# A change to a kernel

A Trainium2 kernel in raw Bass. Each change is traced through the code before it is run; then its result is given, and at the end why.

## The inputs

From the reference program:

~~~python
kernel_name = 'mk_cond_resid_d2_seqx_r8_a7a738'
~~~

The reference program's inputs, by name, type and shape:

~~~text
x: float32 [32, 128, 128]
condB_tauraws: float32 [32]
cond_256: float32 [32, 32]
condB_bn2: float32 [32]
cond_1024: float32 [32, 128]
itok_Sx32_0_1023: int32 [128, 32]
condB_uprev: float32 [32]
mask_SxS_bk0: bool [128, 128]
mask_Sx32_bk1: bool [128, 32]
L0_cond_tau_ctx: float32 []
L0_cond_Wg: float32 [128, 256]
L0_cond_bg: float32 [128]
L0_cond_Wn1: float32 [32, 128]
L0_cond_bn1: float32 [32]
L0_cond_Wsoma: float32 [128, 128]
L0_cond_bsoma: float32 [128]
L0_cond_Wtemp: float32 [128, 128]
L0_cond_btemp: float32 [128]
L0_cond_Wout: float32 [128, 128]
L0_cond_gamma: float32 [128]
L0_cond_beta: float32 [128]
L1_cond_Wq: float32 [128, 128]
L1_cond_bq: float32 [128]
L1_cond_Wk: float32 [128, 128]
L1_cond_bk: float32 [128]
L1_cond_Wv: float32 [128, 128]
L1_cond_bv: float32 [128]
L1_cond_Wo: float32 [128, 128]
L1_cond_bo: float32 [128]
~~~

## The kernel

This version passes the check below. Parts that the changes do not touch are left out, as marked.

~~~python
from contextlib import ExitStack
import numpy as np
import concourse.bass as bass
from concourse import mybir
F32 = mybir.dt.float32
BF16 = mybir.dt.bfloat16
I32 = mybir.dt.int32
U8 = mybir.dt.uint8
ALU = mybir.AluOpType
ACT = mybir.ActivationFunctionType
AX_X = mybir.AxisListType.X
P = 128
B = 32
GB = 4
G = B // GB
W = GB * P
D = 32
Q = 8
NCH = P // Q
NJ = NCH * D // P
H = 16
DH = P // H
K_SPARSE = 32
TERMS_Q = (0, 1, 0, 2, 1, 0)
TERMS_K = (0, 0, 1, 0, 1, 2)
NT = len(TERMS_Q)
KR = NT * DH
SLOT = 64
NU = H // 2
NZ = H // 4
BIG = 1.0e30
NT_RING = 8
PT_RING = 8
SOLO = 12
VS = 8 * D + DH + DH
SCALE = float(1.0 / np.sqrt(np.float32(DH)))
WCOLS = ["wg_x", "wg_ctx", "wsoma", "wtemp", "wout", "wq", "wk", "wv", "wo"]
COLS = ["bg", "bsoma", "btemp", "bq", "bk", "bmod", "bn1", "tau4"]
C_WN1 = len(COLS)
C_BLEND = C_WN1 + D
C_COLS = C_BLEND + D
R_TAU = 4 * P
R_U = R_TAU + D + 1
R_END = R_U + B
C_LT, C_LTM = 0, P
C_A = 2 * P
C_AM = C_A + NCH * D
C_P = C_AM + NCH * D
C_PM = C_P + D
C_T = C_PM + D
C_K = C_T + Q
C_END = C_K + P
VEC_STEPS = ["neg_abs_tau", "neg_relu_tau", "gate_biases", "mod_bias", "q_bias", "k_bias"] + [f"wn2_row{b}" for b in range(GB)] + ["log_decay", "lt",
             "blend_max", "blend_negmax", "decay_arg", "blend_sum", "blend_recip", "blend_4", "half_bw", "decay_p",
             "decay_a", "w_lag", "w_a", "w_rest", "w_mid", "w_b2", "key_no", "w_out", "w_q", "ident_b", "minus_ident_b", "idx_f",
             "mask_f", "idx_plus", "idx_masked"] + [f"hot{j}" for j in range(K_SPARSE)] + ["not_prior", "lam", "use", "not_use",
             "dense_lam", "cnt_one", "cnt_none"]
ACT_STEPS = ["exp_tau", "softplus", "lt", "exp_blend", "decay_p", "apow", "decay_a", "exp_u", "w_b3", "w_a1", "w_a3"]
def vec(name):
    return VEC_STEPS.index(name) + 1
def scal(name):
    return ACT_STEPS.index(name) + 1
def build(nc, x, w, wn2, cols, rows, consts, ident_in, idx, masks, out):
    with ExitStack() as ctx:
        def sb(name, shape, dt=F32):
            return ctx.enter_context(nc.sbuf_tensor(name, shape, dt))
        def sem(name):
            return ctx.enter_context(nc.semaphore(name))
# ... lines 69 to 73 left out
        wn2_row = sb("wn2_row", [P, GB, P])
        cols_sb = sb("cols_sb", [P, C_COLS])
        col = {n: cols_sb[:, k:k + 1] for k, n in enumerate(COLS)}
        wn1 = cols_sb[:, C_WN1:C_WN1 + D]
        bl = cols_sb[:, C_BLEND:C_BLEND + D]
        rows_sb = sb("rows_sb", [P, R_END])
        gamma, beta, bo, bv = [rows_sb[:, k * P:k * P + P] for k in range(4)]
        lt = sb("lt", [P, P])
        decay_a = sb("decay_a", [P, NCH, D])
        decay_p = sb("decay_p", [P, D])
        half_bw = sb("half_bw", [P, P])
        lag_a = sb("lag_a", [P, Q, P], BF16)
        lag_b = sb("lag_b", [P, Q, P], BF16)
        mod_pa = [sb(f"mod_pa{u}", [P, W], BF16) for u in range(2)]
# ... lines 88 to 116 left out
        ARENA = 50 * W + P + 4 * DH
        arena = sb("arena", [P, ARENA])
        at = [0]
        def take(n):
            at[0] += n
            assert at[0] <= ARENA, at[0]
            return arena[:, at[0] - n:at[0]]
        xT, th, ctxT, thd, bh = [], [], [], [], []
# ... lines 125 to 142 left out
        xn = [take(W) for _ in range(2)]
# ... lines 144 to 148 left out
        def stack_at(n):
            return arena[:, n:n + NU * W // 2].bitcast(BF16).rearrange("p (n t) -> p n t", n=NU)
# ... lines 151 to 168 left out
        c_sb = mod_a[1][:, 0:C_END]
        assert C_END <= 4 * W
        pr = bh[1].rearrange("p j n -> p (j n)")
        nt = D + 2
        sp_a, sp_b, sp_c, sp_d, lna = [pr[:, 64 * k:64 * k + nt] for k in range(5)]
        bl_e, bl_m, bl_s, bl_r, bl_4 = pr[:, 320:352], pr[:, 352:353], pr[:, 353:354], pr[:, 354:355], pr[:, 384:512]
        exp_lt, exp_p, apow = pr[:, 640:768], pr[:, 768:800], pr[:, 800:808]
        arg_a = pr[:, 1024:1536]
        exp_a = pr[:, 1536:2048]
        tau34 = sb("tau34", [P, nt])
        weights = arena[:, weights_at:weights_at + 2 * Q * P]
        w_lag = weights[:, 0:Q * P].rearrange("p (q c) -> p q c", q=Q)
        w_rest = weights[:, Q * P:2 * Q * P].rearrange("p (q c) -> p q c", q=Q)
        ps = [ctx.enter_context(nc.psum_tensor(f"ps{u}", [P, 4, W], F32)) for u in range(2)]
        def bank(u, k):
            return ps[u][:, k, :]
        names = (
            "small_loaded wn2_loaded const_loaded x_loaded0 x_loaded1 w_loaded idx_loaded vec_step act_step blend_turned "
            "half_set xT_ps xT_ready ctx_ps ctx_ready wg_ps h1_ps soma_ps gate_tanh h1_ready soma_ready modT_ps "
            "modn_begun modn_ps modT_tanh gated_ready modT_ready modn_ready mod_part1 mod_rest_ready mod_part2 "
            "mod_part3 mod_part1b mod_a_ready gn_ps gn_ready lag_ps prod_ready lag_added state_ps bh_ready "
            "cross_ps cross_ready crossT_ps temporal_ready temp_ps temp_tanh mixed_ready out_ps aggr_begun "
            "stats_ready moments_ready vareps_ready rstd_ready centred xb_ready x1_ready x1b_ready "
            "x1T_ps x1T_ready q_ps k_ps v_ps part1_ready rest1_ps part2_ready rest2_ps part3_ready v_stored "
            "counts_ps table_loaded stack_loaded0 stack_loaded1 logits_begun score_ps negt_ready shifted probT_ps "
# ... lines 194 to 197 left out
        def at_start(i, m, before):
            return isinstance(i, int) and 2 * i + m < before
        def grp(i, m, k=1, c=0):
            return i * (2 * k) + (m * k + c)
        def group_cols(i, m):
            return bass.ds(i * (2 * W) + m * W, W)
        def group_rows(i, m):
            return bass.ds(i * (2 * GB) + m * GB, GB)
        def by_row(ap):
            return ap.rearrange("p (b c) -> p b c", b=GB)
        def each_row(ap):
            return ap.unsqueeze(1).broadcast_to([P, GB, P])
# ... lines 210 to 219 left out
        LAST = G // 2 - 1
        NB2 = 2 * GB
        def last_group(i, m):
            return isinstance(i, int) and 2 * i + m == G - 1
        def closing_bank(i, m, k):
            return bank(0 if last_group(i, m) else m % 2, k)
        def score_bank(c):
            return 2 * (c % 2) if c >= SOLO else 0
        def scores_in_front(c):
            return c if c <= SOLO else c - 1
        def over_octets(step):
            for c in range(2 * B):
                step(c)
        @block.sync
        def _(sp):
            for dst, src, done in ((rows_sb[:], rows.broadcast_to([P, R_END]), "small_loaded"),
# ... lines 236 to 239 left out
                                   (by_row(xn[1]), x_v[:, GB:2 * GB, :], "x_loaded1"),
                                   (idx_i[:], idx, "idx_loaded"), (masks_sb[:], masks, "idx_loaded")):
                sp.dma_start(dst, src).then_inc(s[done], 16)
            for u in range(2):
                sp.sem_inc(s[f"y_stored{u}"], 16)
            def load_x(i, m):
                sp.wait_ge(s["ctx_ps"], grp(i, m, 1, -1))
                sp.wait_ge(s["xb_ready"], grp(i, m, 1, -1))
                sp.dma_start(by_row(xn[m % 2]), x_v[:, group_rows(i, m), :]).then_inc(s[f"x_loaded{m % 2}"], 16)
            with sp.Fori(0, G // 2 - 1) as i:
                for m in (2, 3):
                    load_x(i, m)
            def load_stack(g):
                for which, (parts, terms) in enumerate(((q_parts, TERMS_Q), (k_parts, TERMS_K))):
                    for n, part in enumerate(terms):
                        for slot in range(2):
                            r0 = slot * SLOT + n * DH
                            dst = stack[g % 2][which][r0:r0 + DH, :, :]
                            src = parts[slot * SLOT:(slot + 1) * SLOT, part, g * W:g * W + W]
                            sp.dma_start(dst, src).then_inc(s[f"stack_loaded{g % 2}"], 16)
            def store(g):
                sp.wait_ge(s["y_ready"], GB * (g + 1))
                sp.dma_start(out_v[:, g * GB:g * GB + GB, :], yout[g % 2]).then_inc(s[f"y_stored{g % 2}"], 16)
            sp.wait_ge(s["part3_ready"], 2)
            load_stack(0)
            sp.wait_ge(s["cross_ps"], G - 1)
            sp.wait_ge(s["part3_ready"], 4)
            load_stack(1)
            for g in range(2, G):
                if g >= 3:
                    store(g - 3)
                sp.wait_ge(s["score_ps"], NB2 * (g - 1))
                sp.wait_ge(s["part3_ready"], 2 * (g + 1))
                load_stack(g)
            for g in range(G - 3, G):
                store(g)
            sp.wait_ge(s["y_stored0"], 16 + 16 * G // 2)
            sp.wait_ge(s["y_stored1"], 16 + 16 * G // 2)
        @block.tensor
        def _(pe):
            pe.wait_ge(s["small_loaded"], 48)
            def four(out_bank, lhs, rhs, done):
                for b in range(GB):
                    cs = slice(b * P, b * P + P)
                    mm = pe.matmul(out_bank[:, cs], lhs(cs), rhs(cs), start=True, stop=True)
                mm.then_inc(s[done], 1)
            def turned(out_bank, src, done):
                for b in range(GB):
                    cs = slice(b * P, b * P + P)
                    mm = pe.transpose(out_bank[:, cs], src[:, cs], ident)
                mm.then_inc(s[done], 1)
            def f_x(i, m):
                u = m % 2
                pe.wait_ge(s[f"x_loaded{u}"], i * 16 + 16 * (m // 2 + 1))
                if not at_start(i, m, 2):
                    pe.wait_ge(s["temporal_ready"], grp(i, m, 1, -1))
                turned(bank(u, 0), xn[u], "xT_ps")
            def f_context(i, m):
                u = m % 2
                if at_start(i, m, 1):
                    pe.wait_ge(s["vec_step"], vec("lt"))
                four(bank(u, 1), lambda cs: xn[u][:, cs], lambda cs: lt[:], "ctx_ps")
            def f_soma(i, m):
                u = m % 2
                if at_start(i, m, 1):
                    pe.wait_ge(s["w_loaded"], 16)
                pe.wait_ge(s["xT_ready"], grp(i, m, 1, 1))
                pe.matmul(bank(u, 0), wt["wsoma"], xT[u], start=True, stop=True).then_inc(s["soma_ps"], 1)
            def f_gate(i, m):
                u = m % 2
                pe.matmul(bank(u, 2), wt["wg_x"], xT[u], start=True, stop=False)
                pe.wait_ge(s["ctx_ready"], grp(i, m, 1, 1))
                pe.matmul(bank(u, 2), wt["wg_ctx"], ctxT[u], start=False, stop=True).then_inc(s["wg_ps"], 1)
            def f_hidden(i, m):
                u = m % 2
                if not at_start(i, m, 2):
                    pe.wait_ge(s["centred"], grp(i, m, GB, -GB))
                for b in range(GB):
                    mm = pe.matmul(bank(u, 3)[b * D:b * D + D, 0:P], wn1, xT[u][:, b * P:b * P + P],
                                   start=True, stop=True)
                mm.then_inc(s["h1_ps"], 1)
            def f_modulation(i, m):
                u = m % 2
                pe.wait_ge(s["h1_ready"], grp(i, m, 1, 1))
                if at_start(i, m, 1):
                    pe.wait_ge(s["vec_step"], vec(f"wn2_row{GB - 1}"))
                for b in range(GB):
                    mm = pe.matmul(bank(u, 1)[:, b * P:b * P + P], wn2_row[:, b, :], h1T[u], start=True, stop=True)
                mm.then_inc(s["modT_ps"], 1)
            def f_modulation_n(i, m):
                u = m % 2
                pe.wait_ge(s["modT_ready"], grp(i, m, 1, 1))
                pe.sem_inc(s["modn_begun"], 1)
                for b in range(GB):
                    mm = pe.transpose(bank(u, 1)[:, b * D:b * D + D], modT[u][0:D, b * P:b * P + P], ident[0:D, 0:D])
                mm.then_inc(s["modn_ps"], 1)
            def f_gated(i, m):
                u = m % 2
                pe.wait_ge(s["gated_ready"], grp(i, m, 1, 1))
                turned(bank(u, 2), gT[u], "gn_ps")
            def f_lags(i, m, lags):
                u = m % 2
                for lag in lags:
                    if lag == 0:
                        pe.wait_ge(s["soma_ready"], grp(i, m, 1, 1))
                        pe.wait_ge(s["mod_part3"], grp(i, m, 1, 1))
                        pe.wait_ge(s["mod_part1b"], grp(i, m, 1, 1))
                        if at_start(i, m, 1):
                            pe.wait_ge(s["vec_step"], vec("w_b2"))
                            pe.wait_ge(s["act_step"], scal("w_a3"))
                    if lag == 1:
                        pe.wait_ge(s["modn_ready"], grp(i, m, 1, 1))
                    if lag >= 2:
                        pe.wait_ge(s["prod_ready"], grp(i, m, Q, lag - 1))
                    pe.matmul(bank(u, lag % 2), lag_a[:, lag, :], mod_pa[u][:], start=True, stop=False)
                    pe.matmul(bank(u, lag % 2), lag_b[:, lag, :], mod_pb[u][:], start=False, stop=True)\
                        .then_inc(s["lag_ps"], 1)
            def b_states(i, m, blocks):
                u = m % 2
                for j in blocks:
                    if j == 0:
                        pe.wait_ge(s["gn_ready"], grp(i, m, 1, 1))
                    if j == 0 and not at_start(i, m, 2):
                        pe.wait_ge(s["v_stored"], grp(i, m, 1, -1))
                        pe.wait_ge(s["part3_ready"], grp(i, m, 2, -2))
                    if j == 1 and at_start(i, m, 2) and not at_start(i, m, 1):
                        pe.wait_ge(s["vec_step"], vec("cnt_none"))
                    if j >= 2:
                        pe.wait_ge(s["bh_ready"], grp(i, m, NJ, j - 1))
                    for b in range(GB):
                        if j == 0:
                            pe.wait_ge(s["mod_a_ready"], grp(i, m, GB, b + 1))
                        cs = slice(b * P, b * P + P)
                        mm = pe.matmul(bank(u, 2 + j % 2)[:, cs], mod_a[u][:, b * W + j * P:b * W + j * P + P],
                                       gn[u][:, cs], start=True, stop=True)
                    mm.then_inc(s["state_ps"], 1)
# ... lines 376 to 383 left out
            def b_crossT(i, m):
                u = m % 2
                pe.wait_ge(s["cross_ready"], grp(i, m, 1, 1))
                turned(bank(u, 1), crn[u], "crossT_ps")
            def b_gate(i, m):
                u = m % 2
                pe.wait_ge(s["temporal_ready"], grp(i, m, 1, 1))
                pe.matmul(bank(u, 2), wt["wtemp"], temporalT[u], start=True, stop=True).then_inc(s["temp_ps"], 1)
            def b_out(i, m):
                u = m % 2
                if at_start(i, m, 1):
                    pe.wait_ge(s["vec_step"], vec("w_out"))
                pe.wait_ge(s["mixed_ready"], grp(i, m, 1, 1))
                four(bank(u, 3), lambda cs: sg[u][:, cs], lambda cs: wt["wout"], "out_ps")
# ... lines 398 to 406 left out
            def c_q(i, m):
                pe.wait_ge(s["gn_ready"], (G if isinstance(i, int) and 2 * i + m > G - 3 else grp(i, m, 1, 3)))
                pe.wait_ge(s["temp_tanh"], grp(i, m, 1, 1))
                pe.wait_ge(s["x1T_ready"], grp(i, m, 1, 1))
                if at_start(i, m, 1):
                    pe.wait_ge(s["vec_step"], vec("minus_ident_b"))
                pe.matmul(closing_bank(i, m, 2), wt["wq"], x1T, start=True, stop=True).then_inc(s["q_ps"], 1)
            def c_k(i, m):
                pe.matmul(closing_bank(i, m, 3), wt["wk"], x1T, start=True, stop=True).then_inc(s["k_ps"], 1)
            def c_qk(i, m):
                c_q(i, m)
                c_k(i, m)
            def c_less(i, m, n, part):
                pe.wait_ge(s[("part1_ready", "part2_ready")[part]], grp(i, m, 2, n + 1))
                pe.matmul(closing_bank(i, m, 2 + n), minus_ident_b[:], (q_parts, k_parts)[n][:, part, group_cols(i, m)],
                          start=False, stop=True, skip_group_check=True)\
                    .then_inc(s[("rest1_ps", "rest2_ps")[part]], 1)
            def c_less_both(i, m, part):
                c_less(i, m, 0, part)
                c_less(i, m, 1, part)
            def c_v(i, m):
                pe.wait_ge(s["part3_ready"], grp(i, m, 2, 1))
                four(closing_bank(i, m, 2), lambda cs: x1T[:, cs], lambda cs: wt["wv"], "v_ps")
            def front(i, m):
                f_x(i, m)
                f_soma(i, m)
                pe.wait_ge(s["vec_step"], vec("blend_4"))
                pe.transpose(bank(1, 0)[:, 0:P], bl_4, ident).then_inc(s["blend_turned"], 1)
                f_context(i, m)
                f_hidden(i, m)
                f_gate(i, m)
                f_modulation(i, m)
                f_modulation_n(i, m)
                f_gated(i, m)
                f_lags(i, m, range(Q))
            def step(i, m):
                f_x(i, m + 1)
                f_context(i, m + 1)
                b_states(i, m, range(0, 2))
                f_soma(i, m + 1)
                f_gate(i, m + 1)
                f_hidden(i, m + 1)
                b_states(i, m, range(2, NJ))
                f_modulation(i, m + 1)
                if not at_start(i, m, 1):
                    c_x1T(i, m - 1)
                f_gated(i, m + 1)
                b_cross(i, m)
                f_modulation_n(i, m + 1)
                if not at_start(i, m, 1):
                    c_q(i, m - 1)
                b_crossT(i, m)
                if not at_start(i, m, 1):
                    c_k(i, m - 1)
                f_lags(i, m + 1, range(0, 2))
                if not at_start(i, m, 1):
                    c_less(i, m - 1, 0, 0)
                b_gate(i, m)
                if not at_start(i, m, 1):
                    c_less(i, m - 1, 1, 0)
                f_lags(i, m + 1, range(2, 4))
                if not at_start(i, m, 1):
                    c_less(i, m - 1, 0, 1)
                f_lags(i, m + 1, range(4, 6))
                if not at_start(i, m, 1):
                    c_less(i, m - 1, 1, 1)
                    c_v(i, m - 1)
                b_out(i, m)
                f_lags(i, m + 1, range(6, Q))
                if at_start(i, m, 1):
                    pe.wait_ge(s["vec_step"], vec(f"hot{K_SPARSE - 1}"))
                    for j in range(K_SPARSE):
                        mm = pe.matmul(bank(1, 3)[:, 0:P], ident_b[:], one_hot[:, j, :],
                                       start=(j == 0), stop=(j == K_SPARSE - 1))
                    mm.then_inc(s["counts_ps"], 1)
# ... lines 482 to 550 left out
            def turn_attn(n):
                pe.wait_ge(s["attn_ready"], n + 1)
                pe.transpose(ps[1][:, 3, 2 * P:3 * P], attn[n % 2], ident).then_inc(s["attnT_ps"], 1)
            def project(n):
                pe.wait_ge(s["attnT_ready"], n + 1)
                pe.matmul(ps[1][:, 3, 3 * P:4 * P], attnT[n % 2], wt["wo"], start=True, stop=True).then_inc(s["y_ps"], 1)
# ... lines 557 to 589 left out
        def _(act):
            act.wait_ge(s["x1b_ready"], 1)
            act.activation(table_probe[:], minus_half[:, 0:1], ACT.Exp).then_inc(s["table_loaded"], 1)
            act.wait_ge(s["small_loaded"], 48)
            act.wait_ge(s["vec_step"], vec("neg_abs_tau"))
            act.activation(sp_b, sp_a, ACT.Exp).then_inc(s["act_step"], 1)
            act.wait_ge(s["act_step"], scal("exp_tau"))
            act.activation(sp_c, sp_b, ACT.Ln, bias=1.0).then_inc(s["act_step"], 1)
            def f_x(i, m):
                u = m % 2
                act.wait_ge(s["xT_ps"], grp(i, m, 1, 1))
                act.activation(xT[u], bank(u, 0), ACT.Copy).then_inc(s["xT_ready"], 1)
            def f_context(i, m):
                u = m % 2
                act.wait_ge(s["ctx_ps"], grp(i, m, 1, 1))
                act.activation(ctxT[u], bank(u, 1), ACT.Copy).then_inc(s["ctx_ready"], 1)
            def f_soma(i, m):
                u = m % 2
                act.wait_ge(s["soma_ps"], grp(i, m, 1, 1))
                act.activation(somaT[u], bank(u, 0), ACT.Gelu, bias=col["bsoma"]).then_inc(s["soma_ready"], 1)
            def f_gate(i, m):
                u = m % 2
                if at_start(i, m, 1):
                    act.wait_ge(s["vec_step"], vec("mod_bias"))
                act.wait_ge(s["wg_ps"], grp(i, m, 1, 1))
                act.activation(th[u], bank(u, 2), ACT.Tanh, bias=hb[:, 0:1], scale=0.5).then_inc(s["gate_tanh"], 1)
            def f_hidden(i, m):
                u = m % 2
                act.wait_ge(s["h1_ps"], grp(i, m, 1, 1))
                act.activation(h1T[u], bank(u, 3)[:, 0:P], ACT.Gelu, bias=col["bn1"]).then_inc(s["h1_ready"], 1)
            def f_modulation(i, m):
                u = m % 2
                act.wait_ge(s["modT_ps"], grp(i, m, 1, 1))
                act.activation(thd[u], bank(u, 1), ACT.Tanh, bias=hb[:, 2:3], scale=0.5).then_inc(s["modT_tanh"], 1)
            def f_modulation_n(i, m):
                u = m % 2
                act.wait_ge(s["modn_ps"], grp(i, m, 1, 1))
                act.activation(modn[u], bank(u, 1)[:, 0:P], ACT.Copy).then_inc(s["modn_ready"], 1)
                act.wait_ge(s["modT_ready"], grp(i, m, 1, 1))
                act.activation(mod_pb[u][64:96, :], modT[u][64:96, :], ACT.Copy).then_inc(s["mod_part1b"], 1)
            def f_gated(i, m):
                u = m % 2
                act.wait_ge(s["gn_ps"], grp(i, m, 1, 1))
                act.activation(gn[u], bank(u, 2), ACT.Copy).then_inc(s["gn_ready"], 1)
            def b_cross(i, m):
                u = m % 2
                act.wait_ge(s["cross_ps"], grp(i, m, 1, 1))
                act.activation(crn[u], bank(u, 0), ACT.Copy).then_inc(s["cross_ready"], 1)
            def b_gate(i, m):
                u = m % 2
                act.wait_ge(s["temp_ps"], grp(i, m, 1, 1))
                act.activation(tg[u], bank(u, 2), ACT.Tanh, bias=hb[:, 1:2], scale=0.5).then_inc(s["temp_tanh"], 1)
            def c_x1T(i, m):
                act.wait_ge(s["x1T_ps"], grp(i, m, 1, 1))
                if at_start(i, m, 1):
                    act.wait_ge(s["counts_ps"], 1)
                else:
                    act.wait_ge(s["v_ps"], grp(i, m, 1, 0))
                act.activation(x1T, closing_bank(i, m, 3), ACT.Copy).then_inc(s["x1T_ready"], 1)
            def c_part(i, m, n, part):
                done, ready = ((("q_ps", "k_ps")[n], "part1_ready"), ("rest1_ps", "part2_ready"),
                               ("rest2_ps", "part3_ready"))[part]
                act.wait_ge(s[done], grp(i, m, 2, n + 1) if part else grp(i, m, 1, 1))
                act.activation((q_parts, k_parts)[n][:, part, group_cols(i, m)], closing_bank(i, m, 2 + n), ACT.Identity,
                               bias=hb[:, 3 + n:4 + n]).then_inc(s[ready], 1)
            def c_parts(i, m, part):
                c_part(i, m, 0, part)
                c_part(i, m, 1, part)
            def front(i, m):
                f_x(i, m)
                act.wait_ge(s["const_loaded"], 16)
                act.wait_ge(s["vec_step"], vec("log_decay"))
                act.activation(exp_lt, c_sb[:, C_LT:C_LT + P], ACT.Exp, scale=lna[:, D + 1:D + 2])\
                    .then_inc(s["act_step"], 1)
                act.wait_ge(s["vec_step"], vec("blend_negmax"))
                act.activation(bl_e, bl, ACT.Exp, bias=bl_m).then_inc(s["act_step"], 1)
                act.activation(exp_p, c_sb[:, C_P:C_P + D], ACT.Exp, scale=lna[:, D:D + 1]).then_inc(s["act_step"], 1)
                act.activation(apow, c_sb[:, C_T:C_T + Q], ACT.Exp, scale=lna[:, D:D + 1]).then_inc(s["act_step"], 1)
                act.wait_ge(s["vec_step"], vec("decay_arg"))
                act.activation(exp_a, arg_a, ACT.Exp).then_inc(s["act_step"], 1)
                act.activation(lam, rows_sb[:, R_U:R_U + B], ACT.Exp, scale=-5.0).then_inc(s["act_step"], 1)
                f_soma(i, m)
                f_context(i, m)
                f_hidden(i, m)
                act.wait_ge(s["vec_step"], vec("w_lag"))
                act.activation(lag_b[96:128], w_lag[96:128], ACT.Copy).then_inc(s["act_step"], 1)
                f_gate(i, m)
                f_modulation(i, m)
                act.wait_ge(s["vec_step"], vec("w_rest"))
                for r0 in (32, 96):
                    act.activation(lag_a[r0:r0 + 32], w_rest[r0:r0 + 32], ACT.Copy).then_inc(s["act_step"], 1)
                f_modulation_n(i, m)
                f_gated(i, m)
            def step(i, m):
                f_x(i, m + 1)
                f_context(i, m + 1)
                f_soma(i, m + 1)
                f_gate(i, m + 1)
                f_hidden(i, m + 1)
                f_modulation(i, m + 1)
                if not at_start(i, m, 1):
                    c_x1T(i, m - 1)
                f_gated(i, m + 1)
                b_cross(i, m)
                f_modulation_n(i, m + 1)
                if not at_start(i, m, 1):
                    c_parts(i, m - 1, 0)
                    c_part(i, m - 1, 0, 1)
                b_gate(i, m)
                if not at_start(i, m, 1):
                    c_part(i, m - 1, 1, 1)
                    c_parts(i, m - 1, 2)
                if at_start(i, m, 2) and m == 1:
                    act.wait_ge(s["vec_step"], vec("cnt_one"))
                    act.activation(lncnt[:], cnt1[:], ACT.Ln).then_inc(s["lncnt_ready"], 1)
            def bias_terms(n):
# ... lines 706 to 742 left out
            def move_o(n):
                act.wait_ge(s["pv_ps"], 2 * n + 2)
                if n >= 2:
                    act.wait_ge(s["on_ps"], n - 1)
                act.activation(oT[n % 2], ps[1][:, 2, 0:2 * P], ACT.Copy).then_inc(s["oT_ready"], 1)
            def move_attn(n):
                act.wait_ge(s["attnT_ps"], n + 1)
                act.activation(attnT[n % 2], ps[1][:, 3, 2 * P:3 * P], ACT.Copy).then_inc(s["attnT_ready"], 1)
# ... lines 751 to 774 left out
        def _(dve):
            count = [0]
            def pro(name, ins, waited=True):
                count[0] += 1
                assert VEC_STEPS[count[0] - 1] == name, name
                ins.then_inc(s["vec_step"], 1)
                if waited:
                    dve.wait_ge(s["vec_step"], count[0])
            for n in range(2):
                dve.memset(mod_pb[n][0:64, :], 0.0).then_inc(s["half_set"], 1)
            dve.memset(lag_b[0:64], 0.0).then_inc(s["half_set"], 1)
            dve.memset(wn2_row[:], 0.0).then_inc(s["half_set"], 1)
            dve.wait_ge(s["small_loaded"], 48)
            dve.tensor_copy(tau34[:, 0:D], rows_sb[:, R_TAU:R_TAU + D]).then_inc(s["half_set"], 1)
            dve.tensor_copy(tau34[:, D:D + 1], col["tau4"]).then_inc(s["half_set"], 1)
            dve.tensor_copy(tau34[:, D + 1:D + 2], rows_sb[:, R_TAU + D:R_TAU + D + 1]).then_inc(s["half_set"], 1)
            dve.wait_ge(s["half_set"], 7)
            pro("neg_abs_tau", dve.scalar_tensor_tensor(sp_a, tau34[:], -1.0, tau34[:], ALU.mult, ALU.min))
            pro("neg_relu_tau", dve.tensor_scalar(sp_d, tau34[:], 0.0, -1.0, ALU.max, ALU.mult))
            pro("gate_biases", dve.tensor_scalar(hb[:, 0:2], cols_sb[:, 0:3:2], 0.5, None, ALU.mult))
            pro("mod_bias", dve.tensor_scalar(hb[:, 2:3], col["bmod"], 0.5, None, ALU.mult))
            pro("q_bias", dve.tensor_scalar(hb[:, 3:4], col["bq"], -SCALE, None, ALU.mult))
            pro("k_bias", dve.tensor_copy(hb[:, 4:5], col["bk"]))
            dve.wait_ge(s["wn2_loaded"], 16)
            for b in range(GB):
                rows_of = slice(b * D, b * D + D)
                pro(f"wn2_row{b}", dve.tensor_copy(wn2_row[rows_of, b, :], wn2_sb[rows_of, :]), waited=b == GB - 1)
            dve.wait_ge(s["act_step"], scal("softplus"))
            pro("log_decay", dve.tensor_tensor(lna, sp_d, sp_c, ALU.subtract))
            dve.wait_ge(s["act_step"], scal("lt"))
            pro("lt", dve.tensor_tensor(lt[:], exp_lt, c_sb[:, C_LTM:C_LTM + P], ALU.mult))
            pro("blend_max", dve.tensor_reduce(bl_s, bl, AX_X, ALU.max))
            pro("blend_negmax", dve.tensor_scalar(bl_m, bl_s, -1.0, None, ALU.mult))
            pro("decay_arg", dve.tensor_tensor(arg_a.rearrange("p (k d) -> p k d", d=D),
                                               c_sb[:, C_A:C_A + NCH * D].rearrange("p (k d) -> p k d", d=D),
                                               lna[:, 0:D].unsqueeze(1).broadcast_to([P, NCH, D]), ALU.mult))
            dve.wait_ge(s["act_step"], scal("exp_blend"))
            pro("blend_sum", dve.tensor_reduce(bl_s, bl_e, AX_X, ALU.add))
            pro("blend_recip", dve.reciprocal(bl_r, bl_s))
            pro("blend_4", dve.tensor_scalar(bl_4.rearrange("p (k d) -> p k d", d=D),
# ... lines 815 to 817 left out
            pro("half_bw", dve.tensor_copy(half_bw[:], bank(1, 0)[:, 0:P]))
            dve.wait_ge(s["act_step"], scal("decay_a"))
            pro("decay_p", dve.tensor_tensor(decay_p[:], exp_p, c_sb[:, C_PM:C_PM + D], ALU.mult))
            pro("decay_a", dve.tensor_tensor(decay_a[:].rearrange("p k d -> p (k d)"), exp_a,
# ... lines 822 to 839 left out
            def one_hots(first, last):
                for j in range(first, last):
                    pro(f"hot{j}", dve.tensor_scalar(one_hot[:, j, :], key_no[:], idx_m[:, j:j + 1],
                                                     None, ALU.is_equal), waited=False)
            def late_tables():
                pro("not_prior", dve.tensor_scalar(not_prior[:], masks_sb[:, 0:P], -1.0, 1.0, ALU.mult, ALU.add),
                    waited=False)
                dve.wait_ge(s["act_step"], scal("exp_u"))
                pro("lam", dve.tensor_scalar(lam, lam, 10.0, None, ALU.mult))
                pro("use", dve.tensor_scalar(use_b[:], lam, 1.0, None, ALU.is_ge))
                pro("not_use", dve.tensor_scalar(not_use, use_b[:], -1.0, 1.0, ALU.mult, ALU.add))
                pro("dense_lam", dve.tensor_tensor(dense_lam[:], not_use, lam, ALU.mult))
                dve.wait_ge(s["counts_ps"], 1)
                pro("cnt_one", dve.tensor_scalar(cnt1[:], bank(1, 3)[:, 0:P], 1.0, None, ALU.max), waited=False)
                pro("cnt_none", dve.tensor_scalar(count_none[:], bank(1, 3)[:, 0:P], 0.0, BIG,
                                                  ALU.is_equal, ALU.mult))
            def chunks(ap, a, b):
                return ap.rearrange("p (n q) -> p n q", q=Q)[:, :, a:b]
            def packed(ap, lag):
                return ap[:, 0:(W // Q) * (Q - lag)].rearrange("p (n q) -> p n q", q=Q - lag)
            def f_gated(i, m):
                u = m % 2
                dve.wait_ge(s["xT_ready"], grp(i, m, 1, 1))
                dve.wait_ge(s["gate_tanh"], grp(i, m, 1, 1))
                dve.scalar_tensor_tensor(gT[u], th[u], 1.0, xT[u], ALU.add, ALU.mult).then_inc(s["gated_ready"], 1)
            def f_modulation(i, m):
                u = m % 2
                dve.wait_ge(s["modT_tanh"], grp(i, m, 1, 1))
                dve.tensor_scalar(modT[u], thd[u], 0.5, 1.0, ALU.mult, ALU.add).then_inc(s["modT_ready"], 1)
                dve.tensor_scalar(mod_pa[u][:], thd[u], 0.5, 1.0, ALU.mult, ALU.add).then_inc(s["mod_part1"], 1)
                dve.wait_ge(s["modT_ready"], grp(i, m, 1, 1))
                dve.wait_ge(s["mod_part1"], grp(i, m, 1, 1))
                dve.tensor_tensor(mod_rest[u], modT[u], mod_pa[u][:], ALU.subtract).then_inc(s["mod_rest_ready"], 1)
                dve.wait_ge(s["mod_rest_ready"], grp(i, m, 1, 1))
                dve.tensor_copy(mod_pa[u][64:128, :], mod_rest[u][64:128, :]).then_inc(s["mod_part2"], 1)
                dve.wait_ge(s["mod_part2"], grp(i, m, 1, 1))
                dve.tensor_tensor(mod_pb[u][96:128, :], mod_rest[u][96:128, :], mod_pa[u][96:128, :],
                                  ALU.subtract).then_inc(s["mod_part3"], 1)
            def f_lags(i, m, lags):
                u = m % 2
                for lag in lags:
                    dve.wait_ge(s["lag_ps"], grp(i, m, Q, lag + 1))
                    if lag == 0:
                        if not at_start(i, m, 2):
                            dve.wait_ge(s["x1_ready"], grp(i, m, 1, -1))
                        dve.tensor_tensor(acc[u], bank(u, 0), gT[u], ALU.mult).then_inc(s["prod_ready"], 1)
                        continue
                    if lag >= 3:
                        dve.wait_ge(s["lag_added"], grp(i, m, Q - 1, lag - 2))
                    dve.tensor_tensor(packed(prod[u][lag % 2], lag), chunks(bank(u, lag % 2), 0, Q - lag),
                                      chunks(gT[u], 0, Q - lag), ALU.mult).then_inc(s["prod_ready"], 1)
            def b_states(i, m, blocks):
                u = m % 2
                for j in blocks:
                    dve.wait_ge(s["state_ps"], grp(i, m, NJ, j + 1))
                    dve.tensor_tensor(by_row(bh[u][:, j, :]), by_row(bank(u, 2 + j % 2)), each_row(half_bw[:]),
                                      ALU.mult).then_inc(s["bh_ready"], 1)
            def b_temporal(i, m):
                u = m % 2
                dve.wait_ge(s["lag_added"], grp(i, m, Q - 1, Q - 1))
                dve.wait_ge(s["crossT_ps"], grp(i, m, 1, 1))
                dve.tensor_tensor(temporalT[u], bank(u, 1), acc[u], ALU.add).then_inc(s["temporal_ready"], 1)
            def b_mixed(i, m):
                u = m % 2
                dve.wait_ge(s["temp_tanh"], grp(i, m, 1, 1))
                dve.scalar_tensor_tensor(sg[u], tg[u], 1.0, somaT[u], ALU.add, ALU.mult)\
                    .then_inc(s["mixed_ready"], 1)
# ... lines 907 to 918 left out
            def c_centre(i, m):
                u = m % 2
                for b in range(GB):
                    cs = slice(b * P, b * P + P)
                    dve.scalar_tensor_tensor(ln[u][:, cs], bank(u, 3)[:, cs], moments[:, u, b, 0:1], gamma,
                                             ALU.subtract, ALU.mult).then_inc(s["centred"], 1)
            def c_residual(i, m):
                u = m % 2
                dve.wait_ge(s["rstd_ready"], grp(i, m, 1, 1))
                dve.wait_ge(s["xb_ready"], grp(i, m, 1, 1))
                dve.wait_ge(s["centred"], grp(i, m, GB, GB))
                if not at_start(i, m, 2):
                    dve.wait_ge(s["x1b_ready"], grp(i, m, 1, 0))
                for b in range(GB):
                    cs = slice(b * P, b * P + P)
                    ins = dve.scalar_tensor_tensor(x1g[u][:, cs], ln[u][:, cs], rstd[:, u, b:b + 1], xb[u][:, cs],
                                                   ALU.mult, ALU.add)
                ins.then_inc(s["x1_ready"], 1)
            def c_values(i, m):
                dve.wait_ge(s["v_ps"], grp(i, m, 1, 1))
                dve.tensor_tensor(v_all[:, group_rows(i, m), :], by_row(closing_bank(i, m, 2)), each_row(bv),
                                  ALU.add)\
                    .then_inc(s["v_stored"], 1)
            def front(i, m):
                f_gated(i, m)
                f_modulation(i, m)
                f_lags(i, m, range(Q))
                dve.wait_ge(s["act_step"], scal("w_a3"))
            def step(i, m):
                closes, counts = not at_start(i, m, 1), at_start(i, m, 1)
                b_states(i, m, range(0, 1))
                if closes:
                    c_residual(i, m - 1)
                b_states(i, m, range(1, 2))
                if counts:
                    neighbours()
                    one_hots(0, 8)
                f_gated(i, m + 1)
                b_states(i, m, range(2, NJ))
                if counts:
                    one_hots(8, 12)
                f_modulation(i, m + 1)
                b_temporal(i, m)
                if counts:
                    one_hots(12, 16)
                f_lags(i, m + 1, range(0, 2))
                if counts:
                    one_hots(16, 20)
                f_lags(i, m + 1, range(2, 3))
                if counts:
                    one_hots(20, 24)
                f_lags(i, m + 1, range(3, 4))
                if counts:
                    one_hots(24, 28)
                b_mixed(i, m)
                f_lags(i, m + 1, range(4, 5))
                if counts:
                    one_hots(28, K_SPARSE)
                f_lags(i, m + 1, range(5, 6))
                if closes:
                    c_values(i, m - 1)
                f_lags(i, m + 1, range(6, 7))
                c_moments(i, m)
                f_lags(i, m + 1, range(7, Q))
                c_centre(i, m)
                if counts:
                    late_tables()
                if at_start(i, m, 2) and m == 1:
                    dve.wait_ge(s["lncnt_ready"], 1)
                    dve.tensor_tensor(neg_lc[:], count_none[:], lncnt[:], ALU.subtract).then_inc(s["neg_lc_ready"], 1)
# ... lines 989 to 1004 left out
            def logits(q):
                c, n, z = q // 2, q // NZ, q % NZ
                slot = z % 2
                if z == 0:
                    dve.wait_ge(s["bias_ready"], n + 1)
                if q == 0:
                    dve.wait_ge(s["out_ps"], G - 1)
                if q == NT_RING - 2:
                    dve.wait_ge(s["ctx_ps"], G)
                    dve.wait_ge(s["xT_ps"], G)
                    dve.wait_ge(s["xb_ready"], G)
                if q >= NT_RING:
                    dve.wait_ge(s["probT_ps"], q - NT_RING + 1)
                dve.wait_ge(s["score_ps"], c + 1)
                dve.sem_inc(s["logits_begun"], 1)
# ... lines 1020 to 1070 left out
            def f_inputs(i, m):
                u = m % 2
                if not at_start(i, m, 2):
                    pool.wait_ge(s["x1_ready"], grp(i, m, 1, -1))
                pool.wait_ge(s[f"x_loaded{u}"], i * 16 + 16 * (m // 2 + 1))
                pool.tensor_tensor(by_row(xb[u]), by_row(xn[u]), each_row(beta), ALU.add).then_inc(s["xb_ready"], 1)
# ... lines 1077 to 1083 left out
            def f_lags(i, m, lags):
                u = m % 2
                for lag in lags:
                    pool.wait_ge(s["prod_ready"], grp(i, m, Q, lag + 1))
                    if lag >= 2:
                        pool.wait_ge(s["lag_added"], grp(i, m, Q - 1, lag - 1))
                    a = acc[u].rearrange("p (n q) -> p n q", q=Q)[:, :, lag:Q]
                    pr_ = prod[u][lag % 2][:, 0:(W // Q) * (Q - lag)].rearrange("p (n q) -> p n q", q=Q - lag)
                    pool.tensor_tensor(a, a, pr_, ALU.add).then_inc(s["lag_added"], 1)
            def c_rstd(i, m):
                u = m % 2
                pool.wait_ge(s["vareps_ready"], grp(i, m, 1, 1))
                pool.tensor_tensor(rstd[:, u, :], vareps[:, u, :], minus_half[:], ALU.pow).then_inc(s["rstd_ready"], 1)
            def c_keep(i, m):
                u = m % 2
                pool.wait_ge(s["x1_ready"], grp(i, m, 1, 1))
                pool.tensor_tensor(x1b_all[:, group_rows(i, m), :], by_row(x1g[u]), each_row(bo), ALU.add)\
                    .then_inc(s["x1b_ready"], 1)
            def f_accumulate(i, m):
                f_decayed(i, m, range(0, 3))
                f_lags(i, m, range(1, 5))
                f_decayed(i, m, range(3, GB))
                f_lags(i, m, range(5, Q))
            def front(i, m):
                f_inputs(i, m)
                f_accumulate(i, m)
            def step(i, m):
                f_inputs(i, m + 1)
                if not at_start(i, m, 1):
                    c_keep(i, m - 1)
                f_accumulate(i, m + 1)
                c_rstd(i, m)
            def bias_sum(n):
                pool.wait_ge(s["bias_a"], 2 * (n + 1))
                pool.tensor_tensor(nbias[n % 2], nbias[n % 2], dtmp[n % 2], ALU.add).then_inc(s["bias_ready"], 1)
            def shift(q):
                n, z = q // NZ, q % NZ
                pool.wait_ge(s["negt_ready"], 4 * (q + 1))
                t4 = neg_t[q % NT_RING].rearrange("p (h k) -> p h k", h=4)
                pool.tensor_tensor(t4, t4, neg_max[:, n % 2, 4 * z:4 * z + 4].unsqueeze(2).broadcast_to([P, 4, P]),
                                   ALU.subtract).then_inc(s["shifted"], 1)
# ... lines 1125 to 1144 left out
            pipeline(pool, front, step, end)
            over_octets(octet_step)
_ORDER = ["x", "w", "wn2", "cols", "rows", "consts", "ident", "idx", "masks"]
def shape_constants():
    c = np.zeros((P, C_END), np.float32)
    r = np.arange(P)
    lag = r[None, :] - r[:, None]
    c[:, C_LT:C_LT + P] = np.maximum(lag, 0)
    c[:, C_LTM:C_LTM + P] = lag >= 0
    to_start = np.repeat(np.arange(NCH) * Q, D)[None, :] - r[:, None]
    c[:, C_A:C_A + NCH * D] = np.maximum(to_start, 0)
    c[:, C_AM:C_AM + NCH * D] = to_start > 0
    inside = np.arange(D)[None, :] - (r // D * Q)[:, None]
    c[:, C_P:C_P + D] = np.clip(inside, 0, Q)
    c[:, C_PM:C_PM + D] = (inside >= 0) & (inside < Q)
    c[:, C_T:C_T + Q] = np.arange(Q)[None, :]
    c[:, C_K:C_K + P] = r[None, :]
    return c
def kernel(x, condB_tauraws, cond_256, condB_bn2, cond_1024, itok_Sx32_0_1023, condB_uprev, mask_SxS_bk0,
# ... lines 1164 to 1168 left out
    def arr(a):
        return np.asarray(a)
# ... lines 1171 to 1179 left out
    four = P // D
    bn2 = np.tile(arr(condB_bn2), four)
    columns = {"bg": L0_cond_bg, "bsoma": L0_cond_bsoma, "btemp": L0_cond_btemp, "bq": arr(L1_cond_bq)[order],
               "bk": arr(L1_cond_bk)[order], "bmod": bn2, "bn1": np.tile(arr(L0_cond_bn1), four),
               "tau4": np.tile(taus, four)}
    arrays = {
        "x": arr(x),
        "w": np.stack(weights, axis=1),
        "wn2": np.tile(arr(cond_256).T, (four, four)),
# ... lines 1189 to 1199 left out
    for name in _ORDER:
        a = np.ascontiguousarray(arrays[name])
        ins[f"in_{name}"] = a
        args.append(nc.dram_tensor(f"in_{name}", a.shape, mybir.dt.from_np(a.dtype), kind="ExternalInput").ap())
    out = nc.dram_tensor("out", (B, P, P), F32, kind="ExternalOutput").ap()
# ... lines 1205 to 1207 left out
~~~

## The check

Each version is built for the chip and then run in the instruction-level simulator with its race detector on. The run must end, and the outputs must be finite and agree with the reference within bounds. A version can fail by a data race, a semaphore race, a deadlock, NaN or inf, wrong values, a read of memory that it has not written, or a refusal by the build. The simulator fills memory that was never written with NaN and refuses most reads of bytes that still belong to an earlier tile. The race detector takes semaphore waits and drains, with what follows from them, as order. Queue order serves between TensorE's matmuls and transposes, except in the row-tile case below; on another engine it does not order a compute instruction's write after an earlier compute instruction's read, whatever the distance. It also counts as data races, when nothing orders them, two engines on one PSUM bank and 32-partition quadrant, reads included; two matmuls from different row tiles of one tiling mode into one bank and quadrant; and two Pool instructions in which different Q7 cores both read or both write the same 16 partitions, the cores being counted from each operand's start partition. A wait on an engine's compute instruction covers its earlier compute instructions. Most reads of SBUF or PSUM bytes last written under another tensor's name are refused, padding included.

## Change 1, to the kernel above

~~~diff
--- before.py
+++ after.py
@@ -42,20 +42,19 @@
 R_TAU = 4 * P
 R_U = R_TAU + D + 1
 R_END = R_U + B
-C_LT, C_LTM = 0, P
-C_A = 2 * P
+C_A = 0
 C_AM = C_A + NCH * D
 C_P = C_AM + NCH * D
 C_PM = C_P + D
 C_T = C_PM + D
 C_K = C_T + Q
 C_END = C_K + P
-VEC_STEPS = ["neg_abs_tau", "neg_relu_tau", "gate_biases", "mod_bias", "q_bias", "k_bias"] + [f"wn2_row{b}" for b in range(GB)] + ["log_decay", "lt",
+VEC_STEPS = ["neg_abs_tau", "neg_relu_tau", "gate_biases", "mod_bias", "q_bias", "k_bias"] + [f"wn2_row{b}" for b in range(GB)] + ["log_decay",
              "blend_max", "blend_negmax", "decay_arg", "blend_sum", "blend_recip", "blend_4", "half_bw", "decay_p",
              "decay_a", "w_lag", "w_a", "w_rest", "w_mid", "w_b2", "key_no", "w_out", "w_q", "ident_b", "minus_ident_b", "idx_f",
              "mask_f", "idx_plus", "idx_masked"] + [f"hot{j}" for j in range(K_SPARSE)] + ["not_prior", "lam", "use", "not_use",
              "dense_lam", "cnt_one", "cnt_none"]
-ACT_STEPS = ["exp_tau", "softplus", "lt", "exp_blend", "decay_p", "apow", "decay_a", "exp_u", "w_b3", "w_a1", "w_a3"]
+ACT_STEPS = ["exp_tau", "softplus", "alpha", "exp_blend", "decay_p", "apow", "decay_a", "exp_u", "w_b3", "w_a1", "w_a3"]
 def vec(name):
     return VEC_STEPS.index(name) + 1
 def scal(name):
@@ -78,7 +77,7 @@
         bl = cols_sb[:, C_BLEND:C_BLEND + D]
         rows_sb = sb("rows_sb", [P, R_END])
         gamma, beta, bo, bv = [rows_sb[:, k * P:k * P + P] for k in range(4)]
-        lt = sb("lt", [P, P])
+        alpha = sb("alpha", [P, 1])
         decay_a = sb("decay_a", [P, NCH, D])
         decay_p = sb("decay_p", [P, D])
         half_bw = sb("half_bw", [P, P])
@@ -172,7 +171,7 @@
         nt = D + 2
         sp_a, sp_b, sp_c, sp_d, lna = [pr[:, 64 * k:64 * k + nt] for k in range(5)]
         bl_e, bl_m, bl_s, bl_r, bl_4 = pr[:, 320:352], pr[:, 352:353], pr[:, 353:354], pr[:, 354:355], pr[:, 384:512]
-        exp_lt, exp_p, apow = pr[:, 640:768], pr[:, 768:800], pr[:, 800:808]
+        exp_p, apow = pr[:, 768:800], pr[:, 800:808]
         arg_a = pr[:, 1024:1536]
         exp_a = pr[:, 1536:2048]
         tau34 = sb("tau34", [P, nt])
@@ -184,7 +183,7 @@
             return ps[u][:, k, :]
         names = (
             "small_loaded wn2_loaded const_loaded x_loaded0 x_loaded1 w_loaded idx_loaded vec_step act_step blend_turned "
-            "half_set xT_ps xT_ready ctx_ps ctx_ready wg_ps h1_ps soma_ps gate_tanh h1_ready soma_ready modT_ps "
+            "half_set xT_ps xT_ready ctx_ready wg_ps h1_ps soma_ps gate_tanh h1_ready soma_ready modT_ps "
             "modn_begun modn_ps modT_tanh gated_ready modT_ready modn_ready mod_part1 mod_rest_ready mod_part2 "
             "mod_part3 mod_part1b mod_a_ready gn_ps gn_ready lag_ps prod_ready lag_added state_ps bh_ready "
             "cross_ps cross_ready crossT_ps temporal_ready temp_ps temp_tanh mixed_ready out_ps aggr_begun "
@@ -243,7 +242,7 @@
             for u in range(2):
                 sp.sem_inc(s[f"y_stored{u}"], 16)
             def load_x(i, m):
-                sp.wait_ge(s["ctx_ps"], grp(i, m, 1, -1))
+                sp.wait_ge(s["xT_ps"], grp(i, m, 1, -1))
                 sp.wait_ge(s["xb_ready"], grp(i, m, 1, -1))
                 sp.dma_start(by_row(xn[m % 2]), x_v[:, group_rows(i, m), :]).then_inc(s[f"x_loaded{m % 2}"], 16)
             with sp.Fori(0, G // 2 - 1) as i:
@@ -294,11 +293,6 @@
                 if not at_start(i, m, 2):
                     pe.wait_ge(s["temporal_ready"], grp(i, m, 1, -1))
                 turned(bank(u, 0), xn[u], "xT_ps")
-            def f_context(i, m):
-                u = m % 2
-                if at_start(i, m, 1):
-                    pe.wait_ge(s["vec_step"], vec("lt"))
-                four(bank(u, 1), lambda cs: xn[u][:, cs], lambda cs: lt[:], "ctx_ps")
             def f_soma(i, m):
                 u = m % 2
                 if at_start(i, m, 1):
@@ -308,7 +302,7 @@
             def f_gate(i, m):
                 u = m % 2
                 pe.matmul(bank(u, 2), wt["wg_x"], xT[u], start=True, stop=False)
-                pe.wait_ge(s["ctx_ready"], grp(i, m, 1, 1))
+                pe.wait_ge(s["ctx_ready"], grp(i, m, GB, GB))
                 pe.matmul(bank(u, 2), wt["wg_ctx"], ctxT[u], start=False, stop=True).then_inc(s["wg_ps"], 1)
             def f_hidden(i, m):
                 u = m % 2
@@ -432,7 +426,6 @@
                 f_soma(i, m)
                 pe.wait_ge(s["vec_step"], vec("blend_4"))
                 pe.transpose(bank(1, 0)[:, 0:P], bl_4, ident).then_inc(s["blend_turned"], 1)
-                f_context(i, m)
                 f_hidden(i, m)
                 f_gate(i, m)
                 f_modulation(i, m)
@@ -441,7 +434,6 @@
                 f_lags(i, m, range(Q))
             def step(i, m):
                 f_x(i, m + 1)
-                f_context(i, m + 1)
                 b_states(i, m, range(0, 2))
                 f_soma(i, m + 1)
                 f_gate(i, m + 1)
@@ -599,10 +591,6 @@
                 u = m % 2
                 act.wait_ge(s["xT_ps"], grp(i, m, 1, 1))
                 act.activation(xT[u], bank(u, 0), ACT.Copy).then_inc(s["xT_ready"], 1)
-            def f_context(i, m):
-                u = m % 2
-                act.wait_ge(s["ctx_ps"], grp(i, m, 1, 1))
-                act.activation(ctxT[u], bank(u, 1), ACT.Copy).then_inc(s["ctx_ready"], 1)
             def f_soma(i, m):
                 u = m % 2
                 act.wait_ge(s["soma_ps"], grp(i, m, 1, 1))
@@ -659,8 +647,7 @@
                 f_x(i, m)
                 act.wait_ge(s["const_loaded"], 16)
                 act.wait_ge(s["vec_step"], vec("log_decay"))
-                act.activation(exp_lt, c_sb[:, C_LT:C_LT + P], ACT.Exp, scale=lna[:, D + 1:D + 2])\
-                    .then_inc(s["act_step"], 1)
+                act.activation(alpha[:], lna[:, D + 1:D + 2], ACT.Exp).then_inc(s["act_step"], 1)
                 act.wait_ge(s["vec_step"], vec("blend_negmax"))
                 act.activation(bl_e, bl, ACT.Exp, bias=bl_m).then_inc(s["act_step"], 1)
                 act.activation(exp_p, c_sb[:, C_P:C_P + D], ACT.Exp, scale=lna[:, D:D + 1]).then_inc(s["act_step"], 1)
@@ -669,7 +656,6 @@
                 act.activation(exp_a, arg_a, ACT.Exp).then_inc(s["act_step"], 1)
                 act.activation(lam, rows_sb[:, R_U:R_U + B], ACT.Exp, scale=-5.0).then_inc(s["act_step"], 1)
                 f_soma(i, m)
-                f_context(i, m)
                 f_hidden(i, m)
                 act.wait_ge(s["vec_step"], vec("w_lag"))
                 act.activation(lag_b[96:128], w_lag[96:128], ACT.Copy).then_inc(s["act_step"], 1)
@@ -682,7 +668,6 @@
                 f_gated(i, m)
             def step(i, m):
                 f_x(i, m + 1)
-                f_context(i, m + 1)
                 f_soma(i, m + 1)
                 f_gate(i, m + 1)
                 f_hidden(i, m + 1)
@@ -801,8 +786,6 @@
                 pro(f"wn2_row{b}", dve.tensor_copy(wn2_row[rows_of, b, :], wn2_sb[rows_of, :]), waited=b == GB - 1)
             dve.wait_ge(s["act_step"], scal("softplus"))
             pro("log_decay", dve.tensor_tensor(lna, sp_d, sp_c, ALU.subtract))
-            dve.wait_ge(s["act_step"], scal("lt"))
-            pro("lt", dve.tensor_tensor(lt[:], exp_lt, c_sb[:, C_LTM:C_LTM + P], ALU.mult))
             pro("blend_max", dve.tensor_reduce(bl_s, bl, AX_X, ALU.max))
             pro("blend_negmax", dve.tensor_scalar(bl_m, bl_s, -1.0, None, ALU.mult))
             pro("decay_arg", dve.tensor_tensor(arg_a.rearrange("p (k d) -> p k d", d=D),
@@ -857,6 +840,15 @@
                 return ap.rearrange("p (n q) -> p n q", q=Q)[:, :, a:b]
             def packed(ap, lag):
                 return ap[:, 0:(W // Q) * (Q - lag)].rearrange("p (n q) -> p n q", q=Q - lag)
+            def f_context(i, m):
+                u = m % 2
+                if at_start(i, m, 1):
+                    dve.wait_ge(s["act_step"], scal("alpha"))
+                dve.wait_ge(s["xT_ready"], grp(i, m, 1, 1))
+                for b in range(GB):
+                    cs = slice(b * P, b * P + P)
+                    dve.tensor_tensor_scan(ctxT[u][:, cs], alpha[:].broadcast_to([P, P]), xT[u][:, cs], 0.0,
+                                           ALU.mult, ALU.add).then_inc(s["ctx_ready"], 1)
             def f_gated(i, m):
                 u = m % 2
                 dve.wait_ge(s["xT_ready"], grp(i, m, 1, 1))
@@ -940,6 +932,7 @@
                                   ALU.add)\
                     .then_inc(s["v_stored"], 1)
             def front(i, m):
+                f_context(i, m)
                 f_gated(i, m)
                 f_modulation(i, m)
                 f_lags(i, m, range(Q))
@@ -947,6 +940,7 @@
             def step(i, m):
                 closes, counts = not at_start(i, m, 1), at_start(i, m, 1)
                 b_states(i, m, range(0, 1))
+                f_context(i, m + 1)
                 if closes:
                     c_residual(i, m - 1)
                 b_states(i, m, range(1, 2))
@@ -1010,7 +1004,6 @@
                 if q == 0:
                     dve.wait_ge(s["out_ps"], G - 1)
                 if q == NT_RING - 2:
-                    dve.wait_ge(s["ctx_ps"], G)
                     dve.wait_ge(s["xT_ps"], G)
                     dve.wait_ge(s["xb_ready"], G)
                 if q >= NT_RING:
@@ -1148,9 +1141,6 @@
 def shape_constants():
     c = np.zeros((P, C_END), np.float32)
     r = np.arange(P)
-    lag = r[None, :] - r[:, None]
-    c[:, C_LT:C_LT + P] = np.maximum(lag, 0)
-    c[:, C_LTM:C_LTM + P] = lag >= 0
     to_start = np.repeat(np.arange(NCH) * Q, D)[None, :] - r[:, None]
     c[:, C_A:C_A + NCH * D] = np.maximum(to_start, 0)
     c[:, C_AM:C_AM + NCH * D] = to_start > 0
~~~

### Trace

1. The hunks in order.
- Constants: `C_LT, C_LTM` go, `C_A = 0`, and C_END becomes 512+512+32+32+8+128 = 1224 columns. VEC_STEPS loses "lt"; ACT_STEPS renames "lt" to "alpha".
- Buffers: `lt` [128,128] becomes `alpha` [128,1]; `exp_lt` leaves `pr`; semaphore `ctx_ps` leaves `names`.
- SP: `load_x` waits on `xT_ps` in place of `ctx_ps`.
- PE: `f_context` (bank(u,1)) and its two calls go; `f_gate` waits for `ctx_ready` at grp(i, m, GB, GB).
- ACT: `f_context` and its two calls go; `exp_lt` becomes an Exp of one lna column into `alpha`.
- DVE: `wait_ge(s["act_step"], scal("lt"))` and `pro("lt", ...)` go; a new `f_context` runs four `tensor_tensor_scan`, each adding 1 to `ctx_ready`, and is called in front and step. `logits` drops its `ctx_ps` wait.
- `shape_constants` drops the two lag tables.

2. Does the scan compute the same values? The old product was ctxT[c,t] = sum over t' <= t of x[t',c] times exp(lna*(t-t')). The new recurrence is state = alpha*state + xT[c,t] from 0.0, with alpha = exp(lna[:, D+1]). These agree, restarting for each of the four 128-column rows. Operands are fp32 SBUF on DVE, starting at partition 0, so the Trainium skill's VectorE rule on two SBUF inputs in different quadrants is met.

3. Semaphore counts. `ctx_ready` gains 4 per group. PE waits at grp(0,0,4,4) = 4 for group 0, 8 for group 1, 32 for group 7. These match. "alpha" stands at index 2, so `scal("alpha")` = 3: exp_tau 1, softplus 2, alpha 3. The VEC_STEPS list and the `pro` calls lose the same entry, so the name assertion holds on the printed lines.

4. Is `xn` freed safely? `load_x` at i=0, m=2 waits `xT_ps` >= 1, so group 0's transposes have read xn[0], and `xb_ready` >= 1 covers Pool's read. At i=2, m=3 (group 7) both counts are 6, covering group 5. PE no longer reads xn elsewhere. In `logits`, `xT_ps` >= G covers every PE read of xn.

5. Does bank(u,1) lose an order? Its next PE writer is `f_modulation(m+1)`. The last reader of the bank's earlier contents is `b_temporal(m-1)` on DVE; PE's `f_x(m+1)` waits `temporal_ready` at grp(i, m+1, 1, -1), which is m for i=0 and so covers group m-1. That closes the bank. For bank(u,2), `f_gate(m+1)` writes after `f_soma` waited for `xT_ready`; ACT issued `b_gate(m-1)` a step earlier, and the wait covers that instruction.

6. Could `ctxT[u]` be overwritten while PE reads it? DVE writes group m+1 after `xT_ready` for m+1. ACT had waited `wg_ps` for group m-1 in `f_gate` before that increment, and `wg_ps` is on the matmul that reads ctxT. Ordered. DVE's new read of `xT[u]` precedes `ctx_ready`, then `wg_ps`, then ACT's gate wait, before ACT rewrites xT two groups later.

7. Could the engines deadlock? PE in a step issues `f_x(m+1)`, states 0 and 1, `f_soma`, then `f_gate`. DVE does state 0, then `f_context(m+1)`, needing `xT_ready` from ACT, which needs only `xT_ps`. PE has issued that and state 0 already. `c_residual` comes after the scan and is not needed by `f_gate`. No cycle appears in the printed lines.

8. The removed DVE wait is the remaining item: what went with `dve.wait_ge(s["act_step"], scal("lt"))`? ACT's front has `act.wait_ge(s["const_loaded"], 16)` immediately ahead of the third act_step increment. So the old wait for act_step >= 3 also told DVE that the constants had landed in `c_sb`. The `lt` step itself read `c_sb[:, C_LTM:...]`, and so did `decay_arg` after it.

9. DVE now runs `log_decay`, `blend_max`, `blend_negmax`, then `decay_arg`, which reads `c_sb[:, C_A:C_A + NCH * D]`, columns 0 to 511. The waits ahead of it, from the top of the DVE block, are: `half_set` 7, `small_loaded` 48, `wn2_loaded` 16, act_step >= `scal("softplus")` = 2, and its own `vec_step`. The block is printed without a gap up to there.

10. Does any of these imply `const_loaded`? ACT's softplus is issued before `front`, after `x1b_ready` 1, `small_loaded` 48 and `neg_abs_tau`; the `const_loaded` wait comes later in ACT's stream. `wn2_loaded` and `small_loaded` are other DMAs' semaphores, and the Trainium skill's page "DMA: Bandwidth & Descriptors" says DMAs through the same engine or queue are not ordered by that and only the full completion count means the data landed. The first increment of `x1b_ready` comes from a line left out; printed lines do not tie it to the constants.

11. Is there a later wait that rescues it? `dve.wait_ge(s["act_step"], scal("exp_blend"))` is ACT's fourth step and does follow `const_loaded`, but it stands after `decay_arg`. It covers `decay_p` and `decay_a`, not this read. ACT's wait on `decay_arg` orders ACT behind DVE, the wrong direction.

12. The consequence: the DMA that writes `c_sb` (part of `mod_a[1]`) and the DVE read of columns 0 to 511 have no order. If the read is early, the bytes are unwritten; if late, the values happen to be right. The missing order holds on either timing.

13. Left-out lines (pipeline, end, f_decayed, neighbours, scores, values and others) were not judged. The scan, counts, banks and buffer reuse hold on the printed code. The certain fault is the unordered DMA write and DVE read of `c_sb` at `decay_arg`; an unwritten read is only possible, by timing. The forecast is a data race reported first.

Verdict before the run: it fails with a data race (chance of passing: 6 in 100).

### Result

The version failed with a data race.

~~~text
RaceCondition: Single-core race (core 0)
READ(arena) without proper synchronization with prior op WRITE(arena) that updates const_loaded to 16, but this READ only waited on const_loaded >= 0. The prior op is SDMA packets on HWDGE queue of SP (qSPDynamicHW) engines 0,1,2,3,4,5,6,7,8,9,10,11,12,13,14,15 (#5 on engine 0).
Prior Instruction I-57 :  SP DMACopy out=[dt.float32@arena_set+6144:[[25760, 128], [1, 1224]]] in=[dt.float32@in_consts_set:[[1224, 128], [1, 1224]]] queue=qSPDynamicHW mode=Copy oob_is_err=True cce_op=AluOpType.bypass single_packet=False ant_dge_precooked=True  update:S[const_loaded]+=16
Current Instruction I-4650 : DVE TensorTensor wait:S[vec_step]>=13 out=[dt.float32@arena_set+5120:[[25760, 128], [1, 512]]] in=[dt.float32@arena_set+6144:[[25760, 128], [1, 512]], dt.float32@arena_set+4352:[[25760, 128], [0, 16], [1, 32]]] op=AluOpType.mult  update:S[vec_step]++1
~~~

## Trying a fix

Steps 8 to 12 found this fault: I-57 is the constants' DMA with 1224 columns, and I-4650 is `decay_arg`, waiting on `vec_step` >= 13 (`blend_negmax`) but on `const_loaded` >= 0. DVE needs the full count of 16 before that read; waiting there directly adds no dependence on ACT.

~~~diff
--- before.py
+++ after.py
@@ -789,4 +789,5 @@
             pro("blend_max", dve.tensor_reduce(bl_s, bl, AX_X, ALU.max))
             pro("blend_negmax", dve.tensor_scalar(bl_m, bl_s, -1.0, None, ALU.mult))
+            dve.wait_ge(s["const_loaded"], 16)
             pro("decay_arg", dve.tensor_tensor(arg_a.rearrange("p (k d) -> p k d", d=D),
                                                c_sb[:, C_A:C_A + NCH * D].rearrange("p (k d) -> p k d", d=D),
~~~

The wait puts all sixteen completions of the constants' DMA ahead of DVE's first printed read of `c_sb`, and DVE's later reads follow it. No count or space total changes. The DMA does not depend on DVE in the printed code. What remains is a hidden fault in the new order: `ctx_ready` now comes after DVE's tables, so a left-out wait there for `w_a1` would deadlock. That seems unlikely, because `front` waits for `w_a3` only at its end. Chance of passing: 85 in 100.

The patched version passed the check.

The run confirms that the added wait closes the race and that the feared deadlock does not appear in the checker; the patched version was not run on a chip. The patch cures the fault and keeps the scan whole. It gives up only the freedom to start `decay_arg` before the constants land; the blend maximum and its negation still run ahead. The forecast's remark about a wait for `w_a1` was a guess at left-out lines.

## Why change 1 failed

The deciding rule is the check's: only semaphore waits, drains and what follows from them order a DMA write before another engine's read.

Before the change, the deleted wait for `act_step` >= 3 supplied that order through ACT, whose own wait for the constants came before its third increment. Both `lt` and `decay_arg` relied on it.

A chip could give wrong results: nothing holds DVE back if the DMA is late, and it would then read old bytes. How often is not known.

The trace in hindsight. Steps 8 to 11 decided it by asking what else the deleted wait had covered and listing the waits before `decay_arg`. The counts hold: softplus 2, alpha 3, exp_blend 4, C_END 1224, `ctx_ready` 32 for group 7.

One detail is false. Step 8 places the `const_loaded` wait "immediately ahead of the third act_step increment", but `act.wait_ge(s["vec_step"], vec("log_decay"))` stands between; the order claimed still holds.

Step 10 left `x1b_ready` open because its first increment is in left-out lines. The reported race shows that it gave no order. The pass of the patched version supports steps 2 to 7 under the checker.

To carry over. When a change deletes a semaphore wait, alone or with its step, list what that wait also proved through the signalling engine's earlier waits, such as a DMA having landed, and check every later read or write, on the waiting engine or on one that waits for it, that relied on it.
